# A change to a kernel

A Trainium2 kernel in raw Bass. Each change is traced through the code before it is run; then its result is given, and at the end why.

## The inputs

From the reference program:

~~~python
kernel_name = 'mk_seq_postln_d1_jaxref_r4_cf3726'
_drawn_inputs = setup_inputs
def setup_inputs(seed: int=0):
    np.random.seed(seed)
    _w = jnp.asarray
    def _L0_attn_setup():
        import jax, jax.numpy as jnp
        import numpy as np
        import math
        D_MODEL = 256
        N_HEADS = 16
        D_HEAD = D_MODEL // N_HEADS
        key = jax.random.key(seed)
        k1, k2, k3 = jax.random.split(key, 3)
        x = jax.random.normal(k1, (4, 512, D_MODEL), dtype=jnp.float32)
        s = 1.0 / math.sqrt(D_MODEL)
        W_qkv = jax.random.uniform(k2, (3 * D_MODEL, D_MODEL), jnp.float32, -s, s)
        W_proj = jax.random.uniform(k3, (D_MODEL, D_MODEL), jnp.float32, -s, s)
        return {'x': x, 'W_qkv': W_qkv, 'W_proj': W_proj}
    _L0_attn_in = _L0_attn_setup()
    def _L0_ffn_setup():
        import jax, jax.numpy as jnp
        import numpy as np
        DIM = 256
        HIDDEN = 768
        SCALE = 1.0 / 127.0
        def _dequant(w_int, dtype):
            return w_int.astype(dtype) * jnp.asarray(SCALE, dtype)
        key = jax.random.key(seed)
        k_x, k_g, k_u, k_d = jax.random.split(key, 4)
        x = jax.random.normal(k_x, (4, 512, DIM), dtype=jnp.float32)
        w_gate = jax.random.randint(k_g, (HIDDEN, DIM), -127, 128, dtype=jnp.int32)
        w_up = jax.random.randint(k_u, (HIDDEN, DIM), -127, 128, dtype=jnp.int32)
        w_down = jax.random.randint(k_d, (DIM, HIDDEN), -127, 128, dtype=jnp.int32)
        return {'x': x, 'w_gate': w_gate, 'w_up': w_up, 'w_down': w_down}
    _L0_ffn_in = _L0_ffn_setup()
    _d = {'L0_attn_x': _L0_attn_in['x'], 'L0_attn_W_qkv': _L0_attn_in['W_qkv'], 'L0_attn_W_proj': _L0_attn_in['W_proj'], 'L0_ffn_w_gate': _L0_ffn_in['w_gate'], 'L0_ffn_w_up': _L0_ffn_in['w_up'], 'L0_ffn_w_down': _L0_ffn_in['w_down']}
    _x0 = _d['L0_attn_x']
    _d['L0_attn_x'] = jax.random.normal(jax.random.fold_in(jax.random.key(seed), 1), (8, 1024, 256), dtype=_x0.dtype)
    del _x0
    return _d
def setup_inputs(seed=0):
    import zlib
    import numpy as np
    out = dict(_drawn_inputs(seed))
    spreads = {}
    factors = {}
    for name, (base, spread) in spreads.items():
        noise = np.random.default_rng([zlib.crc32(name.encode()), seed]).standard_normal(out[name].shape)
        drawn = base * np.exp(spread * noise) if base else spread * noise
        out[name] = jnp.asarray(drawn.astype(out[name].dtype))
    for name, factor in factors.items():
        out[name] = (out[name] * factor).astype(out[name].dtype)
    return out
~~~

## The kernel

This version passes the check below. Parts that the changes do not touch are left out, as marked.

~~~python
from contextlib import ExitStack
import concourse.bass as bass
from concourse import mybir
F32 = mybir.dt.float32
BF16 = mybir.dt.bfloat16
F16 = mybir.dt.float16
I32 = mybir.dt.int32
ALU = mybir.AluOpType
ACT = mybir.ActivationFunctionType
AX = mybir.AxisListType
RING = 3
def attention_order(groups, slots, diagonal, units):
# ... lines 13 to 24 left out
    rows, parts, ready, pv_end = {}, {}, {}, {}
# ... lines 26 to 96 left out
def block_kernel(nc, x, w_qkv, w_proj, w_gate, w_up, w_down, out):
    P = 128
    B, T, D = x.shape
    HID = w_gate.shape[0]
    H = 16
    DH = D // H
    NTOK = B * T
    CH = 512
    NCH = NTOK // CH
    TILES = CH // P
    KC = D // P
# ... lines 108 to 113 left out
    SOFT_SCALE = 1.0 / float(DH) ** 0.5
    W_SCALE = 1.0 / 127.0
    LOWEST = -3.0e38
    HI, LO = 0, 1
# ... lines 118 to 137 left out
    def unit_cols(unit):
        return min(QT // 2, unit[1] + 1 - QT // 2 * unit[2])
    def on_diagonal(unit):
        return unit[1] // (QT // 2) == unit[2]
# ... lines 142 to 146 left out
    qk_dram = nc.dram_tensor("qk_parts", [2, 2, D, NTOK], F16, kind="Internal").ap()
    v_dram = nc.dram_tensor("v_rows", [NTOK, D], F32, kind="Internal").ap()
    a_dram = nc.dram_tensor("attn_rows", [NTOK, D], F32, kind="Internal").ap()
    v_tiles = v_dram.rearrange("(c p) d -> p c d", p=P)
    a_tiles = a_dram.rearrange("(c p) d -> p c d", p=P)
    with ExitStack() as ctx:
        def sb(name, shape, dt):
            return ctx.enter_context(nc.sbuf_tensor(name, shape, dt))
        def sem(name):
            return ctx.enter_context(nc.semaphore(name))
        ps = ctx.enter_context(nc.psum_tensor("ps", [P, 8, 512], F32))
        ident = sb("ident", [P, P], F32)
        ident_bf = sb("ident_bf", [P, P], BF16)
# ... lines 160 to 185 stand in the diff
        wgate_b = sb("wgate_b", [P, HC, D], BF16)
        wup_b = sb("wup_b", [P, HC, D], BF16)
        wdown_b = sb("wdown_b", [P, KC, HID], BF16)
        x1 = [sb(f"x1_{i}", [P, TILES, D], F32) for i in range(2)]
        stats = sb("stats", [P, 2, TILES, 6], F32)
        mean_var = sb("mean_var", [P, 2, TILES, 2], F32)
        var_eps = sb("var_eps", [P, 2, TILES], F32)
        rstd = sb("rstd", [P, 2, TILES], F32)
        with ExitStack() as early:
            def sb_early(name, shape, dt):
                return early.enter_context(nc.sbuf_tensor(name, shape, dt))
            wqkv_n = sb_early("wqkv_n", [P, 3 * KC, D], F32)
            wgate_n = sb_early("wgate_n", [P, HC, D], I32)
            wup_n = sb_early("wup_n", [P, HC, D], I32)
            wdown_n = sb_early("wdown_n", [P, KC, HID], I32)
        with ExitStack() as middle:
            def sb_middle(name, shape, dt):
                return middle.enter_context(nc.sbuf_tensor(name, shape, dt))
            q_stack = [sb_middle(f"q_stack{i}", [P, HG // 2, T], F16) for i in range(4)]
            v_flat = [sb_middle(f"v_flat{i}", [P, QT, HG * DH], F32) for i in range(2)]
            k_stack = [sb_middle(f"k_stack{i}", [P, HG // 2, T], F16) for i in range(4)]
            unit_rows = sb_middle("unit_rows", [2, HG // 2, T], F16)
            v_ones = [sb_middle(f"v_ones{i}", [P, QT, HG, 32], F32) for i in range(2)]
            probs = [sb_middle(f"probs{i}", [P, HG, CH], F32) for i in range(RING)]
            row_max = sb_middle("row_max", [P, 2, 2, HG // 2, QT], F32)
            max_parts = sb_middle("max_parts", [P, 3, NM], F16)
            max_rows = sb_middle("max_rows", [3 * NM, P], F16)
            o_sb = sb_middle("o_sb", [P, CH], F32)
# ... lines 214 to 224 stand in the diff
        h_lo = sb("h_lo", [P, HC, CH], F16)
        z_sb = [sb(f"z_sb{i}", [P, TILES, D], F32) for i in range(2)]
        w_loaded = {n: sem(f"w_loaded_{n}") for n in ("qkv", "proj", "gate", "up", "down")}
        consts_ready = sem("consts_ready")
# ... lines 229 to 235 stand in the diff
        pool_passed = sem("pool_passed")
        sp_passed = sem("sp_passed")
        x_loaded = [sem(f"x_loaded{i}") for i in range(4)]
        w_max_done = sem("w_max_done")
        w_max_shared = sem("w_max_shared")
        w_scale_step = sem("w_scale_step")
        x_max_done = sem("x_max_done")
        x_max_shared = sem("x_max_shared")
        scale_step = sem("scale_step")
        scale_ready = sem("scale_ready")
        unit_rows_loaded = sem("unit_rows_loaded")
        xt_ready = sem("xt_ready")
        xt_copied = [sem("xt_copied_act"), sem("xt_copied_dve")]
        qk_ready = sem("qk_ready")
        part_hi_done = sem("part_hi_done")
        qk_bank_free = sem("qk_bank_free")
# ... lines 252 to 275 left out
        y_done = sem("y_done")
# ... lines 277 to 293 left out
        out_stored = [sem(f"out_stored{i}") for i in range(2)]
        def bank_bf(b):
            return ps[:, b, :].bitcast(BF16)
        def bank_flat16(b):
            return ps[:, b, :].bitcast(F16)
        def bank_f16(b):
            return ps[:, b, :].bitcast(F16).rearrange("p (k t) -> p k t", k=KC)
        units = []
# ... lines 302 to 308 stand in the diff
            for kc in range(KC):
                for r in (0, 3):
                    units.append((name, [src[:, r + i, kc * P:(kc + 1) * P] for i in range(3)],
                                  dst[:, kc, r * P:(r + 3) * P]))
# ... lines 313 to 318 stand in the diff
        def unit_bank(unit, b):
            name, tiles, dst = unit
            bank = bank_bf(b) if name in casts else ps[:, b, :]
            return bank[:, 0:len(tiles) * P]
        PAIRS_LOOPED = NCH // 2 - 1
        TURN_HI, TURN_LO = 1, 3
        PAIRS_C = NCH // 2 - 2
        def tile_cols(t):
            return slice(t * P, (t + 1) * P)
        order = attention_order(GROUPS, slots, diagonal,
                                [(unit_cols(u), on_diagonal(u), HG if u[0] is None else 2) for u in max_units])
        after = order.index(("oT", GROUPS - 2, 1)) + 1
        order.insert(after, ("aT",))
        for part in range(2):
            for _ in range(2):
                after = next(k for k in range(after + 1, len(order)) if order[k][0] == "pv")
            order.insert(after + 1, ("pj", part))
# ... lines 336 to 341 left out
        @block.sync
        def _(sp):
            sp.dma_start(wqkv_n[:], w_qkv.rearrange("(r p) d -> p r d", p=P)).then_inc(w_loaded["qkv"], 16)
            for c in range(4):
                sp.dma_start(x_sb[c][:], x_tiles[:, c * TILES:(c + 1) * TILES, :]).then_inc(x_loaded[c], 16)
            sp.dma_start(wproj_n[:], w_proj.rearrange("(r p) d -> p r d", p=P)).then_inc(w_loaded["proj"], 16)
            sp.dma_start(wgate_n[:], w_gate.rearrange("(r p) d -> p r d", p=P)).then_inc(w_loaded["gate"], 16)
            sp.dma_start(wup_n[:], w_up.rearrange("(r p) d -> p r d", p=P)).then_inc(w_loaded["up"], 16)
# ... lines 350 to 357 stand in the diff
                    sp.wait_ge(qk_bank_free, 4 * c + 4 + m + 1)
                    sp.dma_start(
                        qk_dram[m // 2, :, (m % 2) * P:(m % 2 + 1) * P, c * CH:(c + 1) * CH].rearrange("w r t -> r w t"),
                        parts[m][:]).then_inc(parts_stored[m], 16)
                sp.wait_ge(v_copied[0], c + 2)
                sp.wait_ge(v_copied[1], c + 2)
                sp.dma_start(v_tiles[:, c * TILES:(c + 1) * TILES, :], v_sb[c % 2][:]).then_inc(v_stored[c % 2], 16)
            for c in range(NCH - 2):
                chunk_a(c)
            def load_stacks(n, blocks=range(len(PAIRS))):
                b, g = divmod(n, NG)
                for r in blocks:
                    pair = PAIRS[r]
                    for which, stack in ((0, q_stack), (1, k_stack)):
                        src = qk_dram[which, pair[which], g * HG * DH:(g + 1) * HG * DH, b * T:(b + 1) * T]
                        by_side = src.rearrange("(p i r) t -> i r p t", p=HG // 2, i=2)
                        for i in range(2):
                            row = i * SIDE + r * DH
                            sp.dma_start(stack[g][row:row + DH, :, :], by_side[i]).then_inc(stack_loaded[g], 16)
            def load_v(n):
                b, g = divmod(n, NG)
                sp.dma_start(v_flat[n % 2][:], v_tiles[:, b * QT:(b + 1) * QT, g * HG * DH:(g + 1) * HG * DH]
                             ).then_inc(v_loaded[n % 2], 16)
            def load_max_rows(n):
                sp.wait_ge(exp_done, 3 + bank_use["mT", n] + 1)
# ... lines 383 to 388 left out
            def store_attn(n, half):
                b, g = divmod(n, NG)
                sp.wait_ge(s_free, 2 + pair_use["oT", n, half] + 1)
                sp.dma_start(a_tiles[:, b * QT + half * HQ:b * QT + (half + 1) * HQ, g * HG * DH:(g + 1) * HG * DH],
                             attn_sb[half][:].rearrange("p t j d -> p t (j d)")).then_inc(attn_stored[half], 16)
            for m in range(4):
                sp.wait_ge(parts_stored[m], 16 * (T // CH + 1))
            sp.wait_ge(w_cast, 3)
            sp.wait_ge(preset, 4)
            for g in range(4):
                for i in range(2):
                    row = i * SIDE + ROWS
                    sp.dma_start(k_stack[g][row:row + 2, :, :], unit_rows[:]).then_inc(unit_rows_loaded, 16)
# ... lines 402 to 404 left out
            for m in range(4):
                sp.wait_ge(parts_stored[m], 16 * (NCH + 1))
            for par in range(2):
                sp.wait_ge(v_stored[par], 16 * (NCH // 2 + 1))
# ... lines 409 to 413 left out
            def load_xa(c, par):
                sp.dma_start(x_sb[par][:], x_tiles[:, bass.ds(c * TILES, TILES), :]).then_inc(xa_loaded[par], 16)
                sp.dma_start(a_sb[par][:], a_tiles[:, bass.ds(c * TILES, TILES), :]).then_inc(xa_loaded[par], 16)
            for step in order:
                if step[0] == "mT":
                    load_max_rows(step[1])
                elif step[0] == "oT":
                    n, half = step[1:]
                    store_attn(n, half)
                    if (n, half) == (NG, 1):
                        for k in range(2):
                            sp.wait_ge(attn_stored[k], 16 * (NG + 1))
                        load_xa(0, 0)
                        load_xa(1, 1)
                elif step[0] == "pv" and step[2] == NS - 1 and step[1] + NG < GROUPS:
                    sp.wait_ge(pv_done, RING + NS * (step[1] + 1))
                    load_stacks(step[1] + NG)
                elif step[0] == "pv" and step[2] == 1 and step[1] + 2 < GROUPS:
                    sp.wait_ge(v_expanded, step[1] + 1)
                    load_v(step[1] + 2)
            for half in range(2):
                sp.wait_ge(attn_stored[half], 16 * (GROUPS + 1))
            def load_behind(c, par):
                sp.wait_ge(y_done, 2 * c + 2)
                load_xa(c + 2, par)
            def store_out(c, par):
                sp.wait_ge(out_ready, c + 1)
                sp.dma_start(out_tiles[:, bass.ds(c * TILES, TILES), :], z_sb[par][:]).then_inc(out_stored[par], 16)
# ... lines 442 to 450 left out
            for par in range(2):
                sp.wait_ge(out_stored[par], 16 * (NCH // 2 + 1))
        @block.gpsimd
        def _(pool):
            pool.memset(ident[:], 0.0).then_inc(consts_ready, 1)
            pool.wait_ge(consts_ready, 1)
            pool.affine_select(out=ident[:], in_=ident[:], compare_op=ALU.not_equal, fill=1.0, base=0,
                               pattern=[[-1, P]], channel_multiplier=1).then_inc(consts_ready, 1)
            pool.memset(above[:], 0.0).then_inc(consts_ready, 1)
            pool.memset(minus_half[:], -0.5)
            pool.memset(one_of_half[:], 0.0).then_inc(consts_ready, 1)
            pool.wait_ge(consts_ready, 4)
            pool.affine_select(out=above[:], in_=above[:], compare_op=ALU.is_ge, fill=LOWEST,
                               base=0, pattern=[[-1, P + SIDE]], channel_multiplier=1).then_inc(consts_ready, 1)
            pool.tensor_copy(ident_bf[:], ident[:]).then_inc(consts_ready, 1)
            pool.tensor_copy(ident_f16[:], ident[:]).then_inc(consts_ready, 1)
            for h in range(2):
                for i in range(2):
                    side = slice(i * SIDE, (i + 1) * SIDE)
                    pool.wait_ge(consts_ready, 7 + 2 * h + i)
                    pool.tensor_copy(one_of_half[side, h, h * SIDE:(h + 1) * SIDE],
                                     ident[side, side]).then_inc(consts_ready, 1)
            pool.wait_ge(consts_ready, 11)
            def share_x_max(b):
# ... lines 475 to 481 stand in the diff
            for k, (name, n_, b_) in enumerate((("gate", wgate_n, wgate_b), ("up", wup_n, wup_b),
                                                ("down", wdown_n, wdown_b))):
                pool.wait_ge(w_loaded[name], 16)
                pool.tensor_copy(b_[:], n_[:]).then_inc(w_cast, 1)
                pool.wait_ge(w_cast, k + 1)
            for b in range(2, B):
                share_x_max(b)
            for i in range(2):
# ... lines 490 to 521 left out
            def chunk_c(c, has_prev, has_next):
                for hc in range(HC):
# ... lines 524 to 526 left out
                    pool.tensor_tensor(h_lo[:, hc, :], h_sb[hc % 3][:], h_hi[:, hc, :],
                                       ALU.subtract).then_inc(h_lo_done, 1)
                if has_prev:
                    inverse_deviation(1, ln2_step, c - 1)
            chunk_c(0, False, True)
            for c in range(1, NCH - 1):
                chunk_c(c, True, True)
            chunk_c(NCH - 1, True, False)
# ... lines 535 to 566 stand in the diff
            act.sem_inc(o_copied, 1)
            def copy_max_rows(turned, bank):
                act.wait_ge(max_turned, turned)
                act.copy(max_rows[:], bank_flat16(bank)[0:3 * NM, 0:P]).then_inc(exp_done, 1)
            for u, unit in enumerate(late_units):
                act.wait_ge(late_wt_ready, u + 1)
                act.copy(unit[2], unit_bank(unit, 4 + u % 4)).then_inc(late_wt_copied, 1)
            scale_of_batch = act.alloc_register("scale_of_batch")
            act.wait_ge(scale_ready, B)
            def exponential(step):
# ... lines 577 to 582 left out
                act.activation(probs[(NS * n + s) % RING][:, j, 0:w], ps[:, 4 + use % 3, 0:w], ACT.Exp,
                               scale=scale_of_batch).then_inc(exp_done, 1)
            def copy_o(n, half):
                act.wait_ge(pv_done, RING + NS * n + HALF_END[half] + 1)
                act.wait_ge(recip_done, 2 * n + half + 1)
                act.copy(o_sb[:], ps[:, 7, :]).then_inc(o_copied, 1)
            def copy_at(c):
                act.wait_ge(at_ready, 2 * c + 1)
                act.wait_ge(proj_ready, 2 * c + 2)
                act.copy(a_t[:, 0, :], ps[:, 0, :]).then_inc(at_copied[0], 1)
# ... lines 593 to 605 left out
            def split_x1(c, par):
                act.wait_ge(x1_ready, c + 1)
                act.copy(x1_hi_rows[:], x1[par][:]).then_inc(x1_hi_split, 1)
            def x1_high(c):
                act.wait_ge(x1t_ready[0], c + 1)
                act.copy(x1_hi[:], bank_f16(0)).then_inc(x1_done[0], 1)
            def chunk_c(c, par, has_next):
                for hc in range(HC + 1):
                    if hc < HC:
                        act.wait_ge(gate_ready, HC * c + hc + 1)
                        act.wait_ge(h_done, HC * c + hc + 1)
                        act.activation(silu[hc % 2][:], ps[:, 4 + 2 * (hc % 2), :], ACT.Silu,
                                       scale=W_SCALE).then_inc(silu_done, 1)
                    if hc == HC - 1 and has_next:
                        split_x1(c + 1, 1 - par)
                    if hc >= 1:
# ... lines 622 to 624 left out
                        act.copy(h_hi[:, hc - 1, :], h_sb[(hc - 1) % 3][:]).then_inc(h_hi_done, 1)
# ... lines 626 to 628 left out
            for i in range(0, PAIRS_LOOPED):
                for par in range(2):
                    chunk_c(2 * i + par, par, True)
                    x1_high(2 * i + par + 1)
                    copy_at(2 * i + par + 2)
            chunk_c(NCH - 2, 0, True)
            x1_high(NCH - 1)
            chunk_c(NCH - 1, 1, False)
# ... lines 637 to 663 stand in the diff
                dve.tensor_scalar(bits(power), bits(bound), EXPONENT, None, ALU.bitwise_and).then_inc(step, 1)
                dve.tensor_scalar(bits(inverse), bits(bound), EXPONENT, EXPONENT, ALU.bitwise_and,
                                  ALU.bitwise_xor).then_inc(step, 1)
            def scales(b):
                dve.wait_ge(x_max_shared, b + 1)
# ... lines 669 to 710 stand in the diff
            dve.sem_inc(recip_done, 1)
            for half in range(2):
                dve.sem_inc(attn_stored[half], 16)
            dve.wait_ge(consts_ready, 6)
            def row_maxima(step):
                use = pair_use[step]
                p, qt, half = unit = max_units[step[2]]
                w = P * unit_cols(unit)
                banks = ps[:, 2 * (use % 2):2 * (use % 2) + 2, :]
                dve.wait_ge(s_ready, use + 1)
                if p is None:
                    dve.tensor_reduce(row_max[:, half, :, :, qt], banks.rearrange("r i (p k) -> r i p k", p=2)[:, :, :, 0:w],
                                      AX.X, ALU.max).then_inc(s_free, 1)
                else:
                    dve.tensor_reduce(row_max[:, half, :, p, qt], banks[:, :, 0:w], AX.X, ALU.max).then_inc(s_free, 1)
            def split_max(count):
# ... lines 727 to 735 left out
                dve.tensor_scalar(max_parts[:, HI, :], maxima, 1.0 / MAX_UNIT, None, ALU.mult).then_inc(max_step, 1)
                dve.wait_ge(max_step, 2 * count + 2)
                dve.scalar_tensor_tensor(out=max_parts[:, LO, :], in0=maxima, scalar=1.0 / MAX_UNIT,
                                         in1=max_parts[:, HI, :], op0=ALU.mult,
                                         op1=ALU.subtract).then_inc(max_parts_ready, 1)
                dve.wait_ge(max_parts_ready, count + 1)
            def normalise(step):
                use = pair_use[step]
                _, n, half = step
                turned = ps[:, 2 * (use % 2), :].rearrange("p (t j e) -> p t j e", t=HQ, j=HG)
# ... lines 746 to 749 left out
                dve.tensor_tensor(attn_sb[half][:], turned[:, :, :, 0:DH],
                                  recip[:, half].unsqueeze(3).to_broadcast([P, HQ, HG, DH]),
                                  ALU.mult).then_inc(s_free, 1)
            def copy_at(c):
                dve.wait_ge(at_ready, 2 * c + 2)
                dve.wait_ge(proj_ready, 2 * c + 2)
                dve.tensor_copy(a_t[:, 1, :], ps[:, 1, :]).then_inc(at_copied[1], 1)
            def y_bank(c, i, par, k):
# ... lines 758 to 766 stand in the diff
                if TILES - 1 in tiles:
                    last.then_inc(step, 1)
            def ln_variance(ln, step, c):
                dve.wait_ge(step, 3 * c + 1)
                dve.sem_inc(dve_passed, 1)
                for t in range(TILES):
                    last = dve.bn_aggr(mean_var[:, ln, t, :], stats[:, ln, t, :])
                last.then_inc(step, 1)
                dve.wait_ge(step, 3 * c + 2)
                dve.tensor_scalar(var_eps[:, ln, :], mean_var[:, ln, :, 1], EPS, None, ALU.add).then_inc(step, 1)
            def ln_apply(ln, c, buf, done):
                dve.wait_ge(rstd_done[ln], c + 1)
                for t in range(TILES):
                    last = dve.tensor_scalar(buf[:, t, :], buf[:, t, :], mean_var[:, ln, t, 0:1],
                                             rstd[:, ln, t:t + 1], ALU.subtract, ALU.mult)
                last.then_inc(done, 1)
            for step in order:
# ... lines 784 to 789 left out
                elif step[0] == "aT":
# ... lines 791 to 793 left out
                    dve.wait_ge(y_done, 2)
# ... lines 795 to 801 left out
            def z_banks(c, i, par):
                for k in range(2):
# ... lines 804 to 806 left out
                    dve.scalar_tensor_tensor(out=z_sb[par][:, 2 * k:2 * k + 2, :].rearrange("p t d -> p (t d)"),
                                             in0=ps[:, 2 + k, :], scalar=2.0 * W_SCALE,
                                             in1=x1[par][:, 2 * k:2 * k + 2, :].rearrange("p t d -> p (t d)"),
                                             op0=ALU.mult, op1=ALU.add).then_inc(z_done, 1)
            def split_x1(c, par):
                dve.wait_ge(x1_hi_split, c + 1)
                dve.tensor_tensor(x1_lo_rows[:], x1[par][:], x1_hi_rows[:], ALU.subtract).then_inc(x1_lo_split, 1)
            def x1_low(c):
                dve.wait_ge(x1t_ready[1], c + 1)
                dve.tensor_copy(x1_lo[:], bank_f16(1)).then_inc(x1_done[1], 1)
            def hidden(c, hc):
# ... lines 818 to 820 left out
                dve.scalar_tensor_tensor(out=h_sb[hc % 3][:], in0=ps[:, 5 + 2 * (hc % 2), :], scalar=0.5 * W_SCALE,
                                         in1=silu[hc % 2][:], op0=ALU.mult, op1=ALU.mult).then_inc(h_done, 1)
            def chunk_c(c, i, par, has_prev, has_next, has_third):
# ... lines 824 to 831 left out
                if has_next:
                    dve.wait_ge(y_done, 2 * n + 2)
# ... lines 834 to 860 left out
            for c in range(NCH - 3, NCH):
                chunk_c(c, c // 2, c % 2, True, c < NCH - 1, c < NCH - 2)
            z_banks(NCH - 1, PAIRS_LOOPED, 1)
            dve.wait_ge(z_done, 2 * NCH + 2)
            ln_stats(1, ln2_step, NCH - 1, z_sb[1], range(TILES))
            ln_variance(1, ln2_step, NCH - 1)
            ln_apply(1, NCH - 1, z_sb[1], out_ready)
        @block.tensor
        def _(pe):
            def turn_weights(unit, b, ready):
                name, tiles, dst = unit
                for n, tile in enumerate(tiles):
                    last = pe.transpose(unit_bank(unit, b)[:, tile_cols(n)], tile,
                                        ident_bf[:] if name in casts else ident[:])
                last.then_inc(ready, 1)
# ... lines 876 to 911 stand in the diff
                pe.wait_ge(xt_copied[k], NCH + 1)
                pe.wait_ge(v_copied[k], NCH + 1)
            pe.wait_ge(qk_bank_free, 4 * NCH + 4)
            pe.wait_ge(preset, 4)
            pe.wait_ge(consts_ready, 11)
            pe.wait_ge(unit_rows_loaded, 16 * 8)
            pe.sem_inc(pv_done, RING)
            pe.sem_inc(proj_ready, 2)
            def scores_for_max(step):
                use = pair_use[step]
                unit = max_units[step[2]]
                g, (p, qt, half), w = step[1] % NG, unit, P * unit_cols(unit)
# ... lines 924 to 926 left out
                sides = [slice(i * SIDE, (i + 1) * SIDE) for i in range(2)]
                for p, c0 in ((0, 0), (1, CH // 2)) if p is None else ((p, 0),):
                    for i in range(2):
                        rows = slice(i * SIDE, i * SIDE + ROWS)
                        last = pe.matmul(ps[:, 2 * (use % 2) + i, c0:c0 + w], q_stack[g][rows, p, tile_cols(qt)],
                                         k_stack[g][rows, p, half * CH:half * CH + w], start=True,
                                         stop=not on_diagonal(unit))
                    for h, cols in ((0, P), (1, SIDE)) if on_diagonal(unit) else ():
                        for i in range(2):
                            last = pe.matmul(ps[:, 2 * (use % 2) + i, c0 + w - cols:c0 + w], one_of_half[sides[i], h, :],
                                             above[sides[i], i * SIDE:i * SIDE + cols], start=False, stop=h == 1)
                last.then_inc(s_ready, 1)
            def turn_max(step):
# ... lines 940 to 942 left out
                pe.transpose(bank_flat16(bank)[0:3 * NM, 0:P], max_parts[:].rearrange("p a m -> p (a m)"),
                             ident_f16[:]).then_inc(max_turned, 1)
# ... lines 945 to 955 left out
            def values(n, s):
# ... lines 957 to 966 left out
                for j in range(HG):
                    last = pe.matmul(ps[32 * j:32 * j + 32, 7, c0:c0 + w * P], v_ones[n % 2][:, kt, j, :],
                                     probs[(NS * n + s) % RING][:, j, 0:w * P], start=kt == 0, stop=s == HALF_END[half])
                last.then_inc(pv_done, 1)
            def turn_o(step):
# ... lines 972 to 975 left out
                if n == GROUPS - 1:
                    pe.wait_ge(y_done, 2)
                for t in range(HQ):
                    last = pe.transpose(ps[:, 2 * (use % 2), tile_cols(t)], o_sb[:, tile_cols(t)], ident[:])
                last.then_inc(s_ready, 1)
            def turn_late_weights(u):
                name = late_units[u][0]
                pe.wait_ge(w_loaded[name], 16)
                if name in casts:
                    pe.wait_ge(w_cast, casts[name])
                    pe.wait_ge(consts_ready, 6)
# ... lines 987 to 989 left out
            def turn_attn(c, i, par, first=False):
# ... lines 991 to 994 left out
                for kc in range(KC):
                    for t in range(TILES):
                        last = pe.transpose(ps[:, kc, tile_cols(t)], a_sb[par][:, t, kc * P:(kc + 1) * P], ident[:])
                    last.then_inc(at_ready, 1)
            def project(c, tiles=range(TILES)):
                pe.wait_ge(at_copied[0], c + 1)
                pe.wait_ge(at_copied[1], c + 1)
                for t in tiles:
                    for kc in range(KC):
                        last = pe.matmul(ps[:, 2 + t // 2, (t % 2) * D:(t % 2 + 1) * D], a_t[:, kc, tile_cols(t)],
                                         wproj_t[:, kc, :], start=kc == 0, stop=kc == KC - 1)
                    if t % 2:
                        last.then_inc(proj_ready, 1)
# ... lines 1008 to 1031 left out
            def turn_x1(c, part):
                rows, split = ((x1_hi_rows, x1_hi_split), (x1_lo_rows, x1_lo_split))[part]
                pe.wait_ge(split, c + 1)
                for kc in range(KC):
                    for t in range(TILES):
                        last = pe.transpose(bank_f16(part)[:, kc, tile_cols(t)], rows[:, t, kc * P:(kc + 1) * P],
                                            ident_f16[:])
                last.then_inc(x1t_ready[part], 1)
            def chunk_c(c, i, par, has_next, has_third):
                for part in range(2):
                    pe.wait_ge(x1_done[part], c + 1)
                for hc in range(HC):
# ... lines 1044 to 1047 left out
                    for w, bank, ready in ((wgate_t, 4, gate_ready), (wup_t, 5, up_ready)):
                        for kc in range(KC):
                            for part in (x1_hi, x1_lo):
                                last = pe.matmul(ps[:, bank + 2 * (hc % 2), :], w[:, kc, hc * P:(hc + 1) * P], part[:, kc, :],
                                                 start=kc == 0 and part is x1_hi, stop=kc == KC - 1 and part is x1_lo)
                        last.then_inc(ready, 1)
                if has_next:
                    pe.wait_ge(y_done, 2 * c + 4)
                for hc in range(HC):
# ... lines 1057 to 1061 left out
                    for t in range(TILES):
                        for part in (h_hi, h_lo):
                            last = pe.matmul(ps[:, 2 + t // 2, (t % 2) * D:(t % 2 + 1) * D], part[:, hc, tile_cols(t)],
                                             wdown_t[:, hc, :], start=hc == 0 and part is h_hi and t % 2 == 0,
                                             stop=hc == HC - 1 and part is h_lo, skip_group_check=True)
                        if hc == HC - 1 and t % 2:
                            last.then_inc(down_ready, 1)
# ... lines 1069 to 1093 left out
~~~

## The check

Each version is built for the chip and then run in the instruction-level simulator with its race detector on. The run must end, and the outputs must be finite and agree with the reference within bounds. A version can fail by a data race, a semaphore race, a deadlock, NaN or inf, wrong values, a read of memory that it has not written, or a refusal by the build. The simulator fills memory that was never written with NaN and refuses most reads of bytes that still belong to an earlier tile. The race detector takes semaphore waits and drains, with what follows from them, as order. Queue order serves between TensorE's matmuls and transposes, except in the row-tile case below; on another engine it does not order a compute instruction's write after an earlier compute instruction's read, whatever the distance. It also counts as data races, when nothing orders them, two engines on one PSUM bank and 32-partition quadrant, reads included; two matmuls from different row tiles of one tiling mode into one bank and quadrant; and two Pool instructions in which different Q7 cores both read or both write the same 16 partitions, the cores being counted from each operand's start partition. A wait on an engine's compute instruction covers its earlier compute instructions. Most reads of SBUF or PSUM bytes last written under another tensor's name are refused, padding included.

## Change 1, to the kernel above

~~~diff
--- before.py
+++ after.py
@@ -160,26 +160,30 @@
         ident_f16 = sb("ident_f16", [P, P], F16)
         above = sb("above", [P, P + SIDE], BF16)
         one_of_half = sb("one_of_half", [P, 2, P], BF16)
-        w_max = sb("w_max", [P, 2], F32)
-        w_max_all = sb("w_max_all", [P, 2], F32)
-        w_power = sb("w_power", [P, 2], F32)
-        w_scale = sb("w_scale", [P, 2], F32)
-        w_power_qk = sb("w_power_qk", [P, 1], F32)
+        w_max = sb("w_max", [P, 1], F32)
+        w_max_all = sb("w_max_all", [P, 1], F32)
+        w_power = sb("w_power", [P, 1], F32)
+        w_scale = sb("w_scale", [P, 1], F32)
         x_max = sb("x_max", [P, NCH], F32)
         x_max_all = sb("x_max_all", [P, NCH], F32)
         x_bound = sb("x_bound", [P, B], F32)
         x_power = sb("x_power", [P, B], F32)
         x_scale = sb("x_scale", [P, B], F32)
-        qk_scale = sb("qk_scale", [P, B, 2], F32)
+        v_scale = sb("v_scale", [P, B], F32)
         exp_scale = sb("exp_scale", [P, B], F32)
         minus_half = sb("minus_half", [P, TILES], F32)
-        wqkv_t = sb("wqkv_t", [P, KC, 3 * D], F32)
+        wqkv_t = [sb(f"wqkv_t_{part}", [P, KC, 3 * D], F16) for part in ("hi", "lo")]
         wproj_t = sb("wproj_t", [P, KC, D], F32)
         wgate_t = sb("wgate_t", [P, KC, HID], BF16)
         wup_t = sb("wup_t", [P, KC, HID], BF16)
         wdown_t = sb("wdown_t", [P, HC, D], BF16)
         x_sb = [sb(f"x_sb{i}", [P, TILES, D], F32) for i in range(4)]
-        x_t = [sb(f"x_t{i}", [P, KC, CH], F32) for i in range(2)]
+        x1_hi_rows = sb("x1_hi_rows", [P, TILES, D], F16)
+        x1_lo_rows = sb("x1_lo_rows", [P, TILES, D], F16)
+        x1_hi = sb("x1_hi", [P, KC, CH], F16)
+        x1_lo = sb("x1_lo", [P, KC, CH], F16)
+        x_rows = [x1_hi_rows, x1_lo_rows]
+        x_t = [[x1_hi, x1_lo], [sb("x_t_hi", [P, KC, CH], F16), sb("x_t_lo", [P, KC, CH], F16)]]
         parts = [sb(f"parts{i}", [P, 2, CH], F16) for i in range(4)]
         v_sb = [sb(f"v_sb{i}", [P, TILES, D], F32) for i in range(2)]
         wproj_n = sb("wproj_n", [P, KC, D], F32)
@@ -214,11 +218,7 @@
             recip = sb_middle("recip", [P, 2, HQ, HG], F32)
             attn_sb = [sb_middle(f"attn_sb{i}", [P, HQ, HG, DH], F32) for i in range(2)]
         a_sb = v_sb
-        a_t = x_t[0]
-        x1_hi_rows = sb("x1_hi_rows", [P, TILES, D], F16)
-        x1_lo_rows = sb("x1_lo_rows", [P, TILES, D], F16)
-        x1_hi = sb("x1_hi", [P, KC, CH], F16)
-        x1_lo = sb("x1_lo", [P, KC, CH], F16)
+        a_t = sb("a_t", [P, KC, CH], F32)
         silu = [sb(f"silu{i}", [P, CH], F32) for i in range(2)]
         h_sb = [sb(f"h_sb{i}", [P, CH], F32) for i in range(3)]
         h_hi = sb("h_hi", [P, HC, CH], F16)
@@ -229,7 +229,10 @@
         preset = sem("preset")
         w_cast = sem("w_cast")
         wt_ready = sem("wt_ready")
-        wt_copied = [sem("wt_copied_act"), sem("wt_copied_dve")]
+        wt_hi_split = sem("wt_hi_split")
+        wt_lo_split = sem("wt_lo_split")
+        x_hi_split = sem("x_hi_split")
+        x_lo_split = sem("x_lo_split")
         late_wt_ready = sem("late_wt_ready")
         late_wt_copied = sem("late_wt_copied")
         dve_passed = sem("dve_passed")
@@ -302,7 +305,7 @@
         for kc in range(KC):
             for r in (0, 3):
                 units.append(("qkv", [wqkv_n[:, r + i, kc * P:(kc + 1) * P] for i in range(3)],
-                              wqkv_t[:, kc, r * P:(r + 3) * P]))
+                              slice(r * P, (r + 3) * P)))
         for kc in range(KC):
             units.append(("proj", [wproj_n[:, r, kc * P:(kc + 1) * P] for r in range(KC)], wproj_t[:, kc, :]))
         for name, src, dst in (("gate", wgate_b, wgate_t), ("up", wup_b, wup_t)):
@@ -313,6 +316,7 @@
         for hc in range(0, HC, 2):
             units.append(("down", [wdown_b[:, r, (hc + i) * P:(hc + i + 1) * P] for i in range(2) for r in range(KC)],
                           wdown_t[:, hc:hc + 2, :].rearrange("p a b -> p (a b)")))
+        EARLY_ORDER = (0, 2, 1, 3)
         casts = {"gate": 1, "up": 2, "down": 3}
         early_units = [u for u in units if u[0] == "qkv"]
         late_units = [u for u in units if u[0] != "qkv"]
@@ -350,8 +354,7 @@
             sp.dma_start(wdown_n[:], w_down.rearrange("(r p) d -> p r d", p=P)).then_inc(w_loaded["down"], 16)
             def chunk_a(c):
                 if c + 4 < NCH:
-                    sp.wait_ge(xt_ready, 2 * c + 2)
-                    sp.wait_ge(x_max_done, c + 1)
+                    sp.wait_ge(x_lo_split, c + 1)
                     sp.dma_start(x_sb[c % 4][:], x_tiles[:, (c + 4) * TILES:(c + 5) * TILES, :]
                                  ).then_inc(x_loaded[c % 4], 16)
                 for m in range(4):
@@ -475,7 +478,7 @@
                 pool.wait_ge(x_max_done, 2 * b + 2)
                 pool.partition_all_reduce(x_max_all[:, 2 * b:2 * b + 2], x_max[:, 2 * b:2 * b + 2], P,
                                           bass.bass_isa.ReduceOp.max).then_inc(x_max_shared, 1)
-            pool.wait_ge(w_max_done, 2)
+            pool.wait_ge(w_max_done, 1)
             pool.partition_all_reduce(w_max_all[:], w_max[:], P, bass.bass_isa.ReduceOp.max).then_inc(w_max_shared, 1)
             share_x_max(0)
             share_x_max(1)
@@ -535,32 +538,47 @@
             inverse_deviation(1, ln2_step, NCH - 1)
         @block.scalar
         def _(act):
-            for u in range(0, len(early_units), 2):
-                act.wait_ge(wt_ready, u + 1)
-                act.copy(early_units[u][2], unit_bank(early_units[u], u)).then_inc(wt_copied[0], 1)
             act.sem_inc(xt_copied[0], 1)
             act.sem_inc(v_copied[0], 1)
             for m in range(4):
                 act.sem_inc(parts_stored[m], 16)
-            def copy_xt(c):
+            def split_x_hi(c):
+                act.wait_ge(x_loaded[c % 4], 16 * (c // 4) + 16)
+                act.wait_ge(scale_ready, c // 2 + 1)
+                if c:
+                    act.wait_ge(xt_ready, 2 * c - 1)
+                act.activation(x_rows[HI][:], x_sb[c % 4][:], ACT.Copy,
+                               scale=x_scale[:, c // 2:c // 2 + 1]).then_inc(x_hi_split, 1)
+            def split_w_hi(u):
+                act.wait_ge(wt_ready, u + 1)
+                act.activation(wqkv_t[HI][:, u // 2, early_units[u][2]], unit_bank(early_units[u], 2 + u), ACT.Copy,
+                               scale=w_scale[:]).then_inc(wt_hi_split, 1)
+            def copy_xt_hi(c):
                 act.wait_ge(xt_ready, 2 * c + 1)
                 act.wait_ge(v_ready, 2 * c + 2)
-                act.copy(x_t[c % 2][:, 0, :], ps[:, 0, :]).then_inc(xt_copied[0], 1)
+                act.copy(x_t[c % 2][HI][:], bank_f16(0)).then_inc(xt_copied[0], 1)
             def part_hi(c, m):
                 act.wait_ge(qk_ready, 4 * c + m + 1)
                 act.wait_ge(parts_stored[m], 16 * c + 16)
-                act.activation(parts[m][:, HI, :], ps[:, 2 + m, :], ACT.Copy,
-                               scale=qk_scale[:, c // 2, m // 2:m // 2 + 1]).then_inc(part_hi_done, 1)
+                act.copy(parts[m][:, HI, :], ps[:, 2 + m, :]).then_inc(part_hi_done, 1)
             def chunk_a(c):
                 if c + 1 < NCH:
-                    copy_xt(c + 1)
-                act.wait_ge(scale_ready, c // 2 + 1)
-                for m in range(4):
-                    part_hi(c, m)
+                    split_x_hi(c + 1)
+                part_hi(c, 0)
+                part_hi(c, 1)
+                if c + 1 < NCH:
+                    copy_xt_hi(c + 1)
+                part_hi(c, 2)
+                part_hi(c, 3)
                 act.wait_ge(v_ready, 2 * c + 4 + 1)
                 act.wait_ge(v_stored[c % 2], 16 * (c // 2) + 16)
                 act.copy(v_sb[c % 2][:, 0:2, :].rearrange("p t d -> p (t d)"), ps[:, 6, :]).then_inc(v_copied[0], 1)
-            copy_xt(0)
+            split_x_hi(0)
+            for u in EARLY_ORDER[0:2]:
+                split_w_hi(u)
+            copy_xt_hi(0)
+            for u in EARLY_ORDER[2:4]:
+                split_w_hi(u)
             for c in range(NCH):
                 chunk_a(c)
             act.sem_inc(exp_done, 3)
@@ -637,27 +655,34 @@
         @block.vector
         def _(dve):
             dve.wait_ge(w_loaded["qkv"], 16)
-            for which in range(2):
-                dve.tensor_reduce(w_max[:, which:which + 1], wqkv_n[:, 2 * which:2 * which + 2, :], AX.XY, ALU.max,
-                                  apply_absolute_value=True).then_inc(w_max_done, 1)
+            dve.tensor_reduce(w_max[:], wqkv_n[:], AX.XY, ALU.max, apply_absolute_value=True).then_inc(w_max_done, 1)
             def x_maximum(c):
                 dve.wait_ge(x_loaded[c % 4], 16 * (c // 4) + 16)
                 dve.tensor_reduce(x_max[:, c:c + 1], x_sb[c % 4][:], AX.XY, ALU.max,
                                   apply_absolute_value=True).then_inc(x_max_done, 1)
             x_maximum(0)
             x_maximum(1)
-            for u in range(1, len(early_units), 2):
-                dve.wait_ge(wt_ready, u + 1)
-                dve.tensor_copy(early_units[u][2], unit_bank(early_units[u], u)).then_inc(wt_copied[1], 1)
             dve.sem_inc(xt_copied[1], 1)
             dve.sem_inc(qk_bank_free, 4)
             dve.sem_inc(v_copied[1], 1)
             for par in range(2):
                 dve.sem_inc(v_stored[par], 16)
-            def copy_xt(c):
+            def split_x_lo(c):
+                dve.wait_ge(x_hi_split, c + 1)
+                if c:
+                    dve.wait_ge(xt_ready, 2 * c)
+                dve.scalar_tensor_tensor(out=x_rows[LO][:], in0=x_sb[c % 4][:], scalar=x_scale[:, c // 2:c // 2 + 1],
+                                         in1=x_rows[HI][:], op0=ALU.mult, op1=ALU.subtract).then_inc(x_lo_split, 1)
+            def split_w_lo(n):
+                u = EARLY_ORDER[n]
+                dve.wait_ge(wt_hi_split, n + 1)
+                dve.scalar_tensor_tensor(out=wqkv_t[LO][:, u // 2, early_units[u][2]], in0=unit_bank(early_units[u], 2 + u),
+                                         scalar=w_scale[:], in1=wqkv_t[HI][:, u // 2, early_units[u][2]],
+                                         op0=ALU.mult, op1=ALU.subtract).then_inc(wt_lo_split, 1)
+            def copy_xt_lo(c):
                 dve.wait_ge(xt_ready, 2 * c + 2)
                 dve.wait_ge(v_ready, 2 * c + 2)
-                dve.tensor_copy(x_t[c % 2][:, 1, :], ps[:, 1, :]).then_inc(xt_copied[1], 1)
+                dve.tensor_copy(x_t[c % 2][LO][:], bank_f16(1)).then_inc(xt_copied[1], 1)
             def bits(tile):
                 return tile.bitcast(I32)
             def power_and_inverse(power, inverse, bound, step):
@@ -669,42 +694,50 @@
                 dve.scalar_tensor_tensor(out=x_bound[:, b:b + 1], in0=x_max_all[:, 2 * b:2 * b + 1], scalar=TINY,
                                          in1=x_max_all[:, 2 * b + 1:2 * b + 2], op0=ALU.max,
                                          op1=ALU.max).then_inc(scale_step, 1)
-                dve.wait_ge(scale_step, 3 * b + 1)
+                dve.wait_ge(scale_step, 4 * b + 1)
                 power_and_inverse(x_power[:, b:b + 1], x_scale[:, b:b + 1], x_bound[:, b:b + 1], scale_step)
-                dve.wait_ge(scale_step, 3 * b + 3)
-                dve.tensor_scalar(qk_scale[:, b, :], w_scale[:], x_scale[:, b:b + 1], None, ALU.mult)
-                dve.scalar_tensor_tensor(out=exp_scale[:, b:b + 1], in0=x_power[:, b:b + 1], scalar=w_power_qk[:],
-                                         in1=x_power[:, b:b + 1], op0=ALU.mult, op1=ALU.mult).then_inc(scale_ready, 1)
+                dve.wait_ge(scale_step, 4 * b + 3)
+                dve.tensor_scalar(v_scale[:, b:b + 1], x_power[:, b:b + 1], w_power[:], 0.125, ALU.mult,
+                                  ALU.mult).then_inc(scale_step, 1)
+                dve.wait_ge(scale_step, 4 * b + 4)
+                dve.scalar_tensor_tensor(out=exp_scale[:, b:b + 1], in0=v_scale[:, b:b + 1], scalar=SOFT_SCALE,
+                                         in1=v_scale[:, b:b + 1], op0=ALU.mult, op1=ALU.mult).then_inc(scale_ready, 1)
             def part_lo(c, m):
                 dve.wait_ge(part_hi_done, 4 * c + m + 1)
-                dve.scalar_tensor_tensor(out=parts[m][:, LO, :], in0=ps[:, 2 + m, :],
-                                         scalar=qk_scale[:, c // 2, m // 2:m // 2 + 1], in1=parts[m][:, HI, :],
-                                         op0=ALU.mult, op1=ALU.subtract).then_inc(qk_bank_free, 1)
+                dve.tensor_tensor(parts[m][:, LO, :], ps[:, 2 + m, :], parts[m][:, HI, :],
+                                  ALU.subtract).then_inc(qk_bank_free, 1)
             def chunk_a(c):
                 if c + 1 < NCH:
-                    copy_xt(c + 1)
-                for m in range(4):
-                    part_lo(c, m)
+                    split_x_lo(c + 1)
+                part_lo(c, 0)
+                part_lo(c, 1)
+                if c + 1 < NCH:
+                    copy_xt_lo(c + 1)
+                if c + 3 < NCH:
+                    x_maximum(c + 3)
+                part_lo(c, 2)
+                part_lo(c, 3)
                 dve.wait_ge(v_ready, 2 * c + 4 + 2)
                 dve.wait_ge(v_stored[c % 2], 16 * (c // 2) + 16)
                 dve.tensor_copy(v_sb[c % 2][:, 2:4, :].rearrange("p t d -> p (t d)"),
                                 ps[:, 7, :]).then_inc(v_copied[1], 1)
                 if c % 2 == 0 and c + 2 < NCH:
-                    x_maximum(c + 2)
-                    x_maximum(c + 3)
-                if c % 2 and c + 1 < NCH:
                     scales(c // 2 + 1)
-            copy_xt(0)
             dve.wait_ge(w_max_shared, 1)
             dve.tensor_scalar(w_max[:], w_max_all[:], TINY, None, ALU.max).then_inc(w_scale_step, 1)
             dve.wait_ge(w_scale_step, 1)
             power_and_inverse(w_power[:], w_scale[:], w_max[:], w_scale_step)
             dve.wait_ge(w_scale_step, 3)
             dve.tensor_scalar(w_scale[:], w_scale[:], 2.0, None, ALU.mult).then_inc(w_scale_step, 1)
-            dve.scalar_tensor_tensor(out=w_power_qk[:], in0=w_power[:, 0:1], scalar=SOFT_SCALE / 64.0,
-                                     in1=w_power[:, 1:2], op0=ALU.mult, op1=ALU.mult).then_inc(w_scale_step, 1)
-            dve.wait_ge(w_scale_step, 5)
+            dve.wait_ge(w_scale_step, 4)
             scales(0)
+            split_x_lo(0)
+            split_w_lo(0)
+            split_w_lo(1)
+            copy_xt_lo(0)
+            split_w_lo(2)
+            split_w_lo(3)
+            x_maximum(2)
             for c in range(NCH):
                 chunk_a(c)
             dve.sem_inc(s_free, 2)
@@ -758,9 +791,10 @@
                 if k == 0:
                     dve.wait_ge(xa_loaded[par], 32 * i + 32)
                 dve.wait_ge(proj_ready, 2 * c + 2 + k + 1)
-                dve.tensor_tensor(x1[par][:, 2 * k:2 * k + 2, :].rearrange("p t d -> p (t d)"), ps[:, 2 + k, :],
-                                  x_sb[par][:, 2 * k:2 * k + 2, :].rearrange("p t d -> p (t d)"),
-                                  ALU.add).then_inc(y_done, 1)
+                dve.scalar_tensor_tensor(out=x1[par][:, 2 * k:2 * k + 2, :].rearrange("p t d -> p (t d)"),
+                                         in0=ps[:, 2 + k, :], scalar=v_scale[:, c // 2:c // 2 + 1],
+                                         in1=x_sb[par][:, 2 * k:2 * k + 2, :].rearrange("p t d -> p (t d)"),
+                                         op0=ALU.mult, op1=ALU.add).then_inc(y_done, 1)
             def ln_stats(ln, step, c, buf, tiles):
                 for t in tiles:
                     last = dve.bn_stats(stats[:, ln, t, :], buf[:, t, :])
@@ -876,36 +910,47 @@
             pe.wait_ge(consts_ready, 2)
             pe.wait_ge(w_loaded["qkv"], 16)
             for u, unit in enumerate(early_units):
-                turn_weights(unit, u, wt_ready)
-            pe.wait_ge(wt_copied[0], (len(early_units) + 1) // 2)
-            pe.wait_ge(wt_copied[1], len(early_units) // 2)
+                turn_weights(unit, 2 + u, wt_ready)
             pe.sem_inc(v_ready, 4)
             def turn_x(c):
-                pe.wait_ge(x_loaded[c % 4], 16 * (c // 4) + 16)
+                for part, split in ((HI, x_hi_split), (LO, x_lo_split)):
+                    pe.wait_ge(split, c + 1)
+                    pe.wait_ge(xt_copied[part], c + 1)
+                    for kc in range(KC):
+                        for t in range(TILES):
+                            last = pe.transpose(bank_f16(part)[:, kc, tile_cols(t)],
+                                                x_rows[part][:, t, kc * P:(kc + 1) * P], ident_f16[:])
+                    last.then_inc(xt_ready, 1)
+            def queries_or_keys(c, m):
+                pe.wait_ge(qk_bank_free, 4 * c + m + 1)
                 for kc in range(KC):
-                    pe.wait_ge(xt_copied[kc], c + 1)
-                    for t in range(TILES):
-                        last = pe.transpose(ps[:, kc, tile_cols(t)], x_sb[c % 4][:, t, kc * P:(kc + 1) * P], ident[:])
-                    last.then_inc(xt_ready, 1)
+                    for w, part in ((HI, HI), (HI, LO), (LO, HI)):
+                        last = pe.matmul(ps[:, 2 + m, :], wqkv_t[w][:, kc, m * P:(m + 1) * P], x_t[c % 2][part][:, kc, :],
+                                         start=kc == 0 and (w, part) == (HI, HI),
+                                         stop=kc == KC - 1 and w == LO)
+                last.then_inc(qk_ready, 1)
             def chunk_a(c):
+                pe.wait_ge(xt_copied[0], c + 2)
+                pe.wait_ge(xt_copied[1], c + 2)
+                queries_or_keys(c, 0)
+                queries_or_keys(c, 1)
                 if c + 1 < NCH:
                     turn_x(c + 1)
-                pe.wait_ge(xt_copied[0], c + 2)
-                pe.wait_ge(xt_copied[1], c + 2)
-                for m in range(4):
-                    pe.wait_ge(qk_bank_free, 4 * c + m + 1)
-                    for kc in range(KC):
-                        last = pe.matmul(ps[:, 2 + m, :], wqkv_t[:, kc, m * P:(m + 1) * P], x_t[c % 2][:, kc, :],
-                                         start=kc == 0, stop=kc == KC - 1)
-                    last.then_inc(qk_ready, 1)
+                queries_or_keys(c, 2)
+                queries_or_keys(c, 3)
                 for k in range(2):
                     pe.wait_ge(v_copied[k], c + 1)
                     for t in (2 * k, 2 * k + 1):
                         for kc in range(KC):
-                            last = pe.matmul(ps[:, 6 + k, (t % 2) * D:(t % 2 + 1) * D], x_t[c % 2][:, kc, tile_cols(t)],
-                                             wqkv_t[:, kc, 2 * D:3 * D], start=kc == 0, stop=kc == KC - 1)
+                            for part, w in ((HI, HI), (HI, LO), (LO, HI)):
+                                last = pe.matmul(ps[:, 6 + k, (t % 2) * D:(t % 2 + 1) * D],
+                                                 x_t[c % 2][part][:, kc, tile_cols(t)], wqkv_t[w][:, kc, 2 * D:3 * D],
+                                                 start=kc == 0 and (part, w) == (HI, HI),
+                                                 stop=kc == KC - 1 and part == LO)
                     last.then_inc(v_ready, 1)
+            pe.wait_ge(consts_ready, 7)
             turn_x(0)
+            pe.wait_ge(wt_lo_split, len(early_units))
             for c in range(NCH):
                 chunk_a(c)
             for k in range(2):
~~~

### Trace

1. The hunks, in order.
   - Allocations: `w_max`, `w_max_all`, `w_power`, `w_scale` shrink to [P,1]. `qk_scale` gives way to `v_scale` [P,B]. `wqkv_t` becomes an F16 hi/lo pair. `x1_hi_rows`, `x1_lo_rows`, `x1_hi`, `x1_lo` move up and double as `x_rows` and `x_t[0]`.
   - `a_t` becomes a tensor of its own, allocated after `middle`.
   - Semaphores: `wt_copied` goes; `wt_hi_split`, `wt_lo_split`, `x_hi_split`, `x_lo_split` come.
   - The third field of the qkv units becomes a column slice; `EARLY_ORDER` is added.
   - SP: the x reload waits on `x_lo_split`. Pool: `w_max_done` drops to 1.
   - ScalarE: `split_x_hi`, `split_w_hi`, `copy_xt_hi`, an unscaled `part_hi`, and a new order.
   - VectorE: the matching lo halves, new scale arithmetic, `x_maximum` moved, and `y_bank` scaled by `v_scale`.
   - TensorE: weight turns use banks 2 to 5, x turns are F16 in banks 0 and 1, and each product is three matmuls.

2. Scales. XOR with the exponent mask gives 2^(128-E) against a power of 2^(E-127), so power times inverse is 2. Then `x_scale` = 2/x_power, and `w_scale` after the doubling = 4/w_power. Their product is 8/(x_power·w_power), and `v_scale` holds x_power·w_power·0.125, its exact inverse. `exp_scale` = `v_scale`²·SOFT_SCALE matches two scaled factors q and k. V stays scaled through the linear projection, and `y_bank` multiplies by `v_scale[:, c // 2]`; T/CH = 2 chunks per batch. Magnitudes are below 4 for x and 8 for w, safe in F16. The values hold.

3. Scale semaphores. Weights: increments 1, then 2 and 3 from `power_and_inverse`, then 4, with waits 1, 3, 4. Per batch: 1, two, then `v_scale` as the fourth; waits 4b+1, 4b+3, 4b+4. Each VectorE read after a VectorE write has its wait, as the Trainium skill's VectorE page requires.

4. Space and aliasing. x_t was 8 KiB; the x1 set plus the second pair is 12 KiB, so 4 KiB more persistent storage on a total near 160 KiB. `a_t` is [P,2,512] F32, 4 KiB, and lands after `middle` is released, over `q_stack0` (2·1024·2 = 4 KiB). Is group 28, the last on stack 0, still being read? `copy_at(0)` waits on `at_ready`, which follows `("oT", GROUPS - 2, 1)` on TensorE, so group 28's matmuls are covered. Both kc planes are written before `project` reads them. The early and middle regions keep their mutual offsets.

5. Weight split. TensorE turns u = 0..3 into banks 2..5, 384 columns each. ScalarE reads bank 2+u after `wt_ready`, and VectorE after `wt_hi_split` n+1 in the same 0,2,1,3 order. TensorE waits `wt_lo_split` 4 before `queries_or_keys(0, 0)` overwrites bank 2. `w_scale` reaches ScalarE through `scale_ready` 1, which `split_x_hi(0)` awaits. Closed.

6. F16 turns. The eight 128-column blocks fill 2 KiB of one bank, dtype matches input, and `consts_ready` 7 covers `ident_f16`. Bank 0 is rewritten after `xt_copied[0]` c+1, bank 1 after `xt_copied[1]` c+1. `x_t[c % 2]` is rewritten after `v_ready` 2c+2, which is 4+2(c-1), the end of chunk c-2. Closed.

7. Liveness. `scales(c // 2 + 1)` at even c needs maxima c+2 and c+3. For c = 0: `x_maximum(2)` in the prologue, `x_maximum(3)` in chunk 0. For c = 2: 4 in chunk 1, 5 in chunk 2. Chunk 4's load needs only `x_lo_split` 1. ScalarE needs `scale_ready` 2 first in its chunk 1, after VectorE's chunk 0. At the end, chunk 12 takes `x_maximum(15)` and `scales(7)`. No cycle appears.

8. `x_sb` reuse. SP waits `x_lo_split` c+1; VectorE passed `x_hi_split` first, so ScalarE's read is covered, and `x_maximum(c)` is earlier on VectorE. Closed.

9. `x_rows[LO]` reuse. Its only readers are TensorE's lo transposes, and `dve.wait_ge(xt_ready, 2 * c)` covers those of chunk c-1.

10. `x_rows[HI]` reuse. It has two readers per chunk: TensorE's hi transposes, and VectorE's `split_x_lo`, through `in1=x_rows[HI][:]`. The writer `split_x_hi(c)` waits `x_loaded`, `scale_ready` c//2+1 and `xt_ready` 2c-1. That last value counts the HI transposes of chunk c-1 only; TensorE waits on `x_lo_split` after producing it. Does anything order the write behind VectorE's read?

11. Middle trip, c = 5. ScalarE issues it in its chunk 4, after `part_hi(3, 2)`, which waited `qk_ready` 15. TensorE raises 15 after `turn_x(4)`, whose LO half waited `x_lo_split` 5. So VectorE's read in `split_x_lo(4)` is covered. The last trip, c = 15, closes the same way through `part_hi(13, 2)`.

12. First trip, c = 1. ScalarE's predecessors are `split_x_hi(0)`, two `split_w_hi`, `copy_xt_hi(0)`, and two more `split_w_hi`; no `part_hi` has run, since `chunk_a(0)` opens with `split_x_hi(1)`. Their waits:
   - `x_loaded[0]` and `x_loaded[1]` at 16 come from the initial DMAs.
   - `scale_ready` 1 is raised inside `scales(0)`, which stands before `split_x_lo(0)` on VectorE.
   - `wt_ready` comes from TensorE's weight turns.
   - `v_ready` 2 comes from TensorE's `sem_inc` of 4.
   - `xt_ready` 1 is raised before TensorE waits `x_lo_split` 1.

13. Could an indirect path exist? Before `xt_ready` 1, TensorE waits on `consts_ready`, `w_loaded`, `x_hi_split` 1 and `xt_copied[0]` 1; the last two are ScalarE's own. None follows `split_x_lo(0)`. ScalarE never waits `x_lo_split` or `wt_lo_split` here. So VectorE's read of `x1_hi_rows` in `split_x_lo(0)` and ScalarE's overwrite of it in `split_x_hi(1)` are unordered. The Trainium skill's architecture page says engines run in parallel and synchronise only through semaphores; likely timing is no order.

14. Remaining places. The accumulation groups start once at (HI, HI), kc 0, and stop on the last of the six matmuls in both the q/k and v forms. VectorE's `part_lo` follows `part_hi_done`, so the two readers of bank 2+m never overlap. Nothing further.

15. Weighing. Arithmetic, space, banks and liveness close. Step 12 leaves one write after a read across engines without order on every schedule, early in the run. The forecast is a data race on `x1_hi_rows` between `split_x_lo(0)` and `split_x_hi(1)`.

Verdict before the run: it fails with a data race (chance of passing: 8 in 100).

### Result

The version failed with a data race.

~~~text
RaceCondition: Single-core race (core 0)
WRITE(x1_hi_rows) without proper synchronization with prior op READ(x1_hi_rows) which is DVE instruction #13, but this WRITE is only synchronized with DVE instructions through #12.
Prior Instruction I-6836 : DVE TensorScalarPtr wait:S[x_hi_split]>=1 out=[dt.float16@x1_lo_rows_set:[[1024, 128], [1, 1024]]] in=[dt.float32@x_sb0_set:[[1024, 128], [1, 1024]], dt.float32@x_scale_set:[[8, 128], [1, 1]], dt.float16@x1_hi_rows_set:[[1024, 128], [1, 1024]]] op0=AluOpType.mult reverse0=False op1=AluOpType.subtract reverse1=False apply_transpose=False is_tensor_scalar_addr=False is_scalar_tensor_tensor=True is_tensor_tensor_scan=False negate_second_output=False  update:S[x_lo_split]++1
Current Instruction I-2075 : ACT Activation wait:S[xt_ready]>=1 out=[dt.float16@x1_hi_rows_set:[[1024, 128], [1, 1024]]] in=[dt.float32@x_sb1_set:[[1024, 128], [1, 1024]], 0, dt.float32@x_scale_set:[[8, 128], [1, 1]], 0] func=ActivationFunctionType.Copy  update:S[x_hi_split]++1
~~~

## Trying a fix

Steps 12 and 13 found this fault: I-6836 is `split_x_lo(0)`, DVE instruction #13; I-2075 is `split_x_hi(1)`, whose order reaches only #12. The write needs `x_lo_split` at c, besides `xt_ready` at 2c-1 for the HI transposes.

~~~diff
--- before.py
+++ after.py
@@ -548,4 +548,5 @@
                 if c:
                     act.wait_ge(xt_ready, 2 * c - 1)
+                    act.wait_ge(x_lo_split, c)
                 act.activation(x_rows[HI][:], x_sb[c % 4][:], ACT.Copy,
                                scale=x_scale[:, c // 2:c // 2 + 1]).then_inc(x_hi_split, 1)
~~~

Count c of `x_lo_split` is raised by `split_x_lo(c - 1)`, the read that the write must follow. That instruction needs only `x_hi_split` c and `xt_ready` 2c-2, both of earlier turns, so no cycle forms. The next increment follows `x_hi_split` c+1, hence follows the new wait. No space changes. The remaining risk is a second fault that the stop at chunk 1 hid, in left-out lines or in the later use of `a_t`. Chance of passing: 87 in 100.

The patched version passed the check.

The run confirms that `act.wait_ge(x_lo_split, c)` removes the reported race and that no second fault stops the check; the patched version was not run on a chip. The patch cures the fault. From c = 2 an earlier `part_hi` already gave this order, so the wait adds order at c = 1 alone. There `split_x_hi(1)` can no longer overlap `split_x_lo(0)`; the rest of the change stays. The words "needs only" above name the own waits of `split_x_lo(c - 1)`; it also stands behind VectorE's earlier instructions, none of which waits for `split_x_hi(c)`.

## Why change 1 failed

The rule is the check's: a write needs order, from semaphore waits or drains and what follows from them, after every earlier read of the same bytes on another engine. Before the change no split rows existed in this phase: TensorE turned `x_sb` directly, and its reload waited for both readers, through `xt_ready` and `x_max_done`. The Trainium skill's architecture page calls unsynchronised concurrent access a real hazard. On a chip a late VectorE read could give wrong low parts; usual timing may hide it.

The trace in hindsight. The trace reached the reported pair by the right cause. Steps 10, 12 and 13 decided it, and step 11's count holds: 4·3+2+1 = 15, after `turn_x(4)`.

Step 4's link from `("oT", GROUPS - 2, 1)` to `at_ready` rests partly on left-out lines. Step 2 takes `EXPONENT` as the exponent mask, though its definition is not printed. The patched version's pass settles, for the simulator, the doubts about scales, space and liveness, since it adds one wait only.

To carry over. When a buffer gains readers on two engines, check that its next writer is ordered after both, by its own waits or through others, and trace the first reuse separately, before waits from the steady loop begin to cover it.
